# A change to a kernel

A Trainium2 kernel in raw Bass. Each change is traced through the code before it is run; then its result is given, and at the end why.

## The inputs

From the reference program:

~~~python
kernel_name = 'mk_xattn_ffn_d1_seqx_r8_1ece05'
~~~

The reference program's inputs, by name, type and shape:

~~~text
x: float32 [16, 256, 128]
ctx_768: float32 [16, 64, 96]
L0_xattn_Wq: float32 [128, 128]
L0_xattn_bq: float32 [128]
L0_xattn_Wk: float32 [96, 128]
L0_xattn_bk: float32 [128]
L0_xattn_Wv: float32 [96, 128]
L0_xattn_bv: float32 [128]
L0_xattn_Wo: float32 [128, 128]
L0_xattn_bo: float32 [128]
L0_ffn_gate_w: float32 [64, 128]
L0_ffn_gate_bias: float32 [64]
L0_ffn_eg_w: float32 [64, 64, 128]
L0_ffn_eu_w: float32 [64, 64, 128]
L0_ffn_ed_w: float32 [64, 128, 64]
L0_ffn_sg_w: float32 [128, 128]
L0_ffn_su_w: float32 [128, 128]
L0_ffn_sd_w: float32 [128, 128]
~~~

## The kernel

This version passes the check below. Parts that the changes do not touch are left out, as marked.

~~~python
from contextlib import ExitStack
import numpy as np
import concourse.bass as bass
from concourse import mybir
F32 = mybir.dt.float32
BF16 = mybir.dt.bfloat16
I32 = mybir.dt.int32
U32 = mybir.dt.uint32
ALU = mybir.AluOpType
ACT = mybir.ActivationFunctionType
AX = mybir.AxisListType
P = 128
B = 16
TPB = 2
TOK = TPB * P
KV = 64
D = 128
DC = 96
NH = 16
DH = D // NH
HP = NH // 2
VW = 2 * (DH + 1)
E = 64
INTER = 64
G = 8
TOPK = 6
QUAD = 4
SLOTS = 4
PAGES = E + B * TOK * TOPK // P
NQ = PAGES // QUAD
CODE, EXPERT, WEIGHT = D, D + 1, D + 2
PC = D + 3
FILL = B * TOK * TOPK // P // B
FIRST_FILL = PAGES % FILL
FILLS = PAGES // FILL
FILLS_AHEAD = 1 + (E - FIRST_FILL) // FILL + 1
NO_CODE = 1000000
SCALE = 1.0 / float(np.sqrt(DH))
EPS = 1e-5
BIG = 3.0e38
TAKEN = -1.0e38
ROUTE_STEPS = 20
PLACE_STEPS = 21
NCONST = 9
MADE = 12
def build(nc, x, ctx_rows, wq, bq, wk, bk, wv, bv, wo, bo, gate_w, gate_bias, eg, eu, ed, sg, su, sd, out, pages, results):
    with ExitStack() as ctx:
        def sb(name, shape, dt=F32):
            return ctx.enter_context(nc.sbuf_tensor(name, shape, dt))
        def ps(name, cols):
            return ctx.enter_context(nc.psum_tensor(name, [P, cols], F32))
        def sem(name):
            return ctx.enter_context(nc.semaphore(name))
        bank_s = [ps(f"bank_s{j}", 1024) for j in range(TPB)]
        bank_q = ps("bank_q", 512)
        bank_o = ps("bank_o", 512)
        bank_r = ps("bank_r", 512)
        bank_w = ps("bank_w", 512)
        xt_ps = [bank_s[0][:, i * 512:(i + 1) * 512] for i in range(2)]
        gu_ps = [bank_s[1][:, i * 512:(i + 1) * 512] for i in range(2)]
        w_gu = sb("w_gu", [P, E, 2 * INTER])
        w_d = sb("w_d", [INTER, E, D])
        sg_t = sb("sg_t", [D, P])
# ... lines 64 to 67 left out
        ident = sb("ident", [P, P])
        before = sb("before", [P, P])
        before_h = sb("before_h", [P, P], BF16)
        ones_h = sb("ones_h", [P, P], BF16)
        head_mask = sb("head_mask", [P, NH])
        iota_e = sb("iota_e", [P, E])
        zeros = sb("zeros", [P, E])
        wq_s = sb("wq_s", [D, D])
        wk_s = sb("wk_s", [DC, D])
# ... lines 77 to 79 left out
        bqs_s = sb("bqs_s", [D, 1])
# ... lines 81 to 99 left out
        xn = sb("xn", [P, TPB, D])
        xn_t = sb("xn_t", [P, TOK])
        ctx_t = sb("ctx_t", [DC, P])
        q_t = sb("q_t", [P, TOK])
        k_t = sb("k_t", [P, KV])
        k_exp = sb("k_exp", [P, NH, KV])
        v_all = sb("v_all", [P, B, HP, VW])
        mx = sb("mx", [P, TPB, NH])
        minus_max = sb("minus_max", [P, NH])
        p_s = sb("p_s", [P, TPB, NH * KV])
        p_t = sb("p_t", [P, TPB, HP * P])
        rsum = sb("rsum", [P, TPB * NH])
        o_s = sb("o_s", [P, TPB * NH, DH])
        o_t = sb("o_t", [P, TOK])
# ... lines 114 to 162 left out
        values_zeroed = sem("values_zeroed")
        silu_loaded = sem("silu_loaded")
        zeroed, made, halved, empty_ready = sem("zeroed"), sem("made"), sem("halved"), sem("empty_ready")
        dve_made, bvrep_ready, bias_done, bias_ready = sem("dve_made"), sem("bvrep_ready"), sem("bias_done"), sem("bias_ready")
# ... lines 167 to 169 left out
        xc_ready, xn_ready, xt_done, xts_ready = sem("xc_ready"), sem("xn_ready"), sem("xt_done"), sem("xts_ready")
        qkv_done, k_ready, q_ready = sem("qkv_done"), sem("k_ready"), sem("q_ready")
        kexp_ready, vblk_ready = sem("kexp_ready"), sem("vblk_ready")
        negated = sem("negated")
        scores_done, mx_done, shifted, p_ready = sem("scores_done"), sem("mx_done"), sem("shifted"), sem("p_ready")
        pt_done, pt_ready, pv_done = sem("pt_done"), sem("pt_ready"), sem("pv_done")
        rsum_done, o_ready, ot_done, ot_ready = sem("rsum_done"), sem("o_ready"), sem("ot_done"), sem("ot_ready")
        wo_done, x2_done = sem("wo_done"), sem("x2_done")
        x2c_ready, xn2_ready, x2t_done, x2t_ready = sem("x2c_ready"), sem("xn2_ready"), sem("x2t_done"), sem("x2t_ready")
# ... lines 179 to 199 left out
        def line(ap):
            return ap.rearrange("(a n) -> a n", a=1)
        def col(ap):
            return ap.rearrange("(p a) -> p a", a=1)
        def stages(b):
            return 0 <= b + 2 < B, b + 1 < B, 0 <= b < B, 1 <= b <= B, 2 <= b <= B + 1, 3 <= b
        def phase1(body):
            for b in range(-1, 4):
                body(b, b % 2)
            return range(4, B - 4, 2), range(B - 4, B + 3)
# ... lines 210 to 212 left out
            def load_ctx(b):
                for half in range(2):
                    sp.dma_start(ctx_s[half * KV:(half + 1) * KV, :], ctx_rows[bass.ds(b, 1), :, :].rearrange(
                        "a s d -> (a s) d")).then_inc(ctx_in, 16)
# ... lines 217 to 223 left out
            def prefill(k):
                sp.wait_ge(prefilled, 16 * (k + 1))
                sp.dma_start(fill_v[bass.ds(k, 1), :, :].rearrange("k p c -> (k p) c"),
                             empty[:, :, :].rearrange("p r c -> p (r c)")).then_inc(prefilled, 16)
# ... lines 228 to 283 left out
        def _(pool):
# ... lines 285 to 297 left out
            pool.affine_select(out=head_mask[:, :], in_=head_mask[:, :], compare_op=ALU.is_ge, fill=0.0, base=0,
                               pattern=[[-DH, NH]], channel_multiplier=1).then_inc(halved, 1)
            pool.wait_ge(halved, 1)
            pool.affine_select(out=head_mask[:, :], in_=head_mask[:, :], compare_op=ALU.is_ge, fill=0.0, base=DH - 1,
                               pattern=[[DH, NH]], channel_multiplier=-1).then_inc(made, 1)
            pool.iota(iota_e[:, :], [[1, E]], base=0, channel_multiplier=0,
                      allow_small_or_imprecise_dtypes=True).then_inc(made, 1)
            pool.iota(base2[:, :], [[P, E]], base=2 * P, channel_multiplier=0,
                      allow_small_or_imprecise_dtypes=True).then_inc(made, 1)
            for t in range(TPB):
                pool.iota(payload[t][:, :, CODE].bitcast(I32), [[1, TOPK]], base=t * P * TOPK - TOK * TOPK,
                          channel_multiplier=TOPK).then_inc(made, 1)
            pool.memset(v_all[:, :, :, :], 0.0).then_inc(values_zeroed, 1)
            def inverse_deviations(b, side, first, after):
                part = slice(first, after)
                pool.tensor_tensor(ve[:, part], mv[:, part, 1], eps_s[:, part], ALU.add).then_inc(ve_done, 1)
                pool.wait_ge(ve_done, b + 3)
                pool.tensor_tensor(rstd[side][:, part], ve[:, part], minus_half[:, part], ALU.pow).then_inc(rstd_done, 1)
            def centre(n, dst, part, centred):
                pool.tensor_tensor(dst[:, :, :], xb[:, bass.ds(TPB * n, TPB), :], mv[:, part, 0:1].to_broadcast([P, TPB, D]),
                                   ALU.subtract).then_inc(centred, 1)
            of_x, of_x2 = slice(0, TPB), slice(TPB, 2 * TPB)
            def expand_k(n):
                pool.wait_ge(k_ready, n + 1)
                pool.tensor_tensor(k_exp[:, :, :], k_t[:, :].unsqueeze(1).to_broadcast([P, NH, KV]),
                                   head_mask[:, :].unsqueeze(2).to_broadcast([P, NH, KV]),
                                   ALU.mult).then_inc(kexp_ready, 1)
            def wait_payload(n, t):
                pool.wait_ge(place_ready, TPB * n + t + 1)
                pool.wait_ge(payload_x, TPB * n + t + 1)
                pool.wait_ge(prefilled, 16 * (n + FILLS_AHEAD))
            def scatter(t, ks=range(TOPK)):
                for k in ks:
                    pool.indirect_dma_start(out=pages[:, :], out_offset=bass.IndirectOffsetOnAxis(
                        ap=place_i[t][:, k:k + 1], axis=0), in_=payload[t][:, k, :],
                        in_offset=None).then_inc(scattered[t], 16)
            def body(b, side):
                s0, s1, s2, so, s3, s4 = stages(b)
                if s3:
                    pool.wait_ge(mv2_done, TPB * (b - 1))
                    if not isinstance(b, int) or b >= 4:
                        pool.wait_ge(payload_x, TPB * (b - 3))
                    centre(b - 2, xn2[side], of_x2, x2c_ready)
                if s0:
                    pool.wait_ge(mv1_done, TPB * (b + 3))
                    pool.wait_ge(xt_done, b + 2)
                if s0 or s3:
                    inverse_deviations(b, side, 0 if s0 else TPB, 2 * TPB if s3 else TPB)
                if s3:
                    pool.wait_ge(rstd_done, b + 3)
                    pool.wait_ge(x2c_ready, b - 1)
                    pool.tensor_tensor(xn2[side][:, :, :], xn2[side][:, :, :],
                                       rstd[side][:, of_x2].unsqueeze(2).to_broadcast([P, TPB, D]), ALU.mult).then_inc(xn2_ready, TPB)
                if s0:
                    centre(b + 2, xn, of_x, xc_ready)
                if s1:
                    expand_k(b + 1)
                if s4:
                    wait_payload(b - 3, 0)
                    scatter(0)
                    wait_payload(b - 3, 1)
                    scatter(1)
            pool.wait_ge(mv1_done, TPB)
            inverse_deviations(-2, 0, 0, TPB)
            centre(0, xn, of_x, xc_ready)
            loop, last = phase1(body)
# ... lines 364 to 368 left out
            def quads(i):
                for j in range(SLOTS):
# ... lines 371 to 373 left out
                    for g in range(QUAD):
                        pool.indirect_dma_start(out=results[:, :], out_offset=bass.IndirectOffsetOnAxis(
                            ap=codes[j][:, g:g + 1], axis=0), in_=y_s[j][:, g, :], in_offset=None,
                            bounds_check=B * TOK * TOPK - 1, oob_is_err=False).then_inc(y_out[j], 16)
            for i in range(0, NQ // SLOTS):
                quads(i)
        @block.scalar
        def _(act):
            def copy(dst, src):
                return act.activation(dst, src, ACT.Copy)
            def transposed_x(n):
                act.wait_ge(xt_done, n + 1)
                copy(xn_t[:, :], bank_q[:, 0:TOK]).then_inc(xts_ready, 1)
                copy(ctx_t[:, :], bank_q[0:DC, TOK:TOK + P]).then_inc(xts_ready, 1)
            def evacuate_qk(n):
                act.wait_ge(qkv_done, n + 1)
                act.activation(k_t[:, :], bank_q[:, TOK:TOK + KV], ACT.Identity, bias=bk_s[:, 0:1]).then_inc(k_ready, 1)
                act.activation(q_t[:, :], bank_q[:, 0:TOK], ACT.Identity, bias=bqs_s[:, 0:1], scale=SCALE).then_inc(q_ready, 1)
            def transposed_x2(n):
                act.wait_ge(x2t_done, n + 1)
                copy(x2_t[:, :], bank_r[:, 0:TOK]).then_inc(x2t_ready, 1)
                copy(x_all[:, bass.ds(n * TOK, TOK)], bank_r[:, 0:TOK]).then_inc(x2t_ready, 1)
            def exps(b, j):
                if j == 0:
                    act.wait_ge(shifted, b + 1)
                    act.activation(p_s[:, j, :], p_s[:, j, :], ACT.Exp).then_inc(p_ready, 1)
                else:
                    act.wait_ge(negated, b + 1)
                    for h in range(NH):
                        part = slice(h * KV, (h + 1) * KV)
                        last = act.activation(p_s[:, j, part], bank_s[j][:, part], ACT.Exp, bias=minus_max[:, h:h + 1])
                    last.then_inc(p_ready, 1)
            def copy_pt(b, j):
                act.wait_ge(pt_done, TPB * b + j + 1)
                copy(p_t[:, j, :], bank_s[j][:, :]).then_inc(pt_ready, 1)
            def sigmoid_exp(n):
                act.wait_ge(logit_done, n + 1)
                act.activation(sig[:, :, :].rearrange("p t e -> p (t e)"), bank_r[:, TOK:TOK + TPB * E], ACT.Exp,
                               scale=-1.0).then_inc(sig_ready, 1)
            def evacuate_v(n):
                for h in range(2):
                    rows = slice(h * KV, (h + 1) * KV)
                    copy(v_all[rows, bass.ds(n, 1), :, h * (DH + 1):h * (DH + 1) + DH].rearrange("p b a d -> p (b a) d"),
                         bank_q[rows, TOK + KV:TOK + KV + D].rearrange("p (a h d) -> p a h d", h=2, d=DH)[
                             :, :, h, :]).then_inc(vblk_ready, 1)
            def scale_x(n, side):
                act.wait_ge(xc_ready, n + 1)
                for t in range(TPB):
                    act.activation(xn[:, t, :], xn[:, t, :], ACT.Identity, scale=rstd[side][:, t:t + 1]).then_inc(xn_ready, 1)
            def copy_ranks(n):
                act.wait_ge(ranks_done, n + 1)
                act.wait_ge(placed, PLACE_STEPS * TPB * n)
                copy(ranks[:, :, :, :].rearrange("p a t e -> p (a t e)"), bank_r[:, 0:TOK]).then_inc(ranks_ready, 1)
            def fill_payload(n, side, t):
                act.wait_ge(xn2_ready, TPB * n + t + 1)
                act.wait_ge(scattered[t], 16 * TOPK * n)
                copy(payload[t][:, :, 0:D], xn2[side][:, t, :].unsqueeze(1).to_broadcast([P, TOPK, D])).then_inc(payload_x, 1)
            def gate_up_weights(w):
                act.wait_ge(wgu_done, w + 2)
                copy(w_gu[:, bass.ds(4 * w, 4), :].rearrange("p e (u i) -> p u e i", u=2),
                     bank_w[:, :].rearrange("p (u e i) -> p u e i", u=2, e=4)).then_inc(wgu_ready, 1)
            def down_weights(w):
                act.wait_ge(wd_done, w + 2)
                for a in range(2):
                    copy(w_d[:, bass.ds(4 * w, 4), :].rearrange("p (j a) h -> p j a h", a=2)[:, :, a, :],
                         bank_w[a * INTER:(a + 1) * INTER, 0:2 * P].rearrange("p (j h) -> p j h", j=2)).then_inc(wd_ready, 1)
            def body(b, side):
                s0, s1, s2, so, s3, s4 = stages(b)
                if s1:
                    transposed_x(b + 1)
                if s4:
                    copy_ranks(b - 3)
                    fill_payload(b - 3, 1 - side, 0)
                if s2:
                    exps(b, 0)
                if s1:
                    evacuate_qk(b + 1)
                if s2:
                    exps(b, 1)
                if s3:
                    transposed_x2(b - 2)
                if so:
                    act.wait_ge(ot_done, b)
                    copy(o_t[:, :], bank_o[:, 0:TOK]).then_inc(ot_ready, 1)
                if s3:
                    sigmoid_exp(b - 2)
                if s2:
                    copy_pt(b, 0)
                if s1:
                    evacuate_v(b + 1)
                if s4:
                    fill_payload(b - 3, 1 - side, 1)
                if s2:
                    copy_pt(b, 1)
                if s0:
                    scale_x(b + 2, side)
                if s2:
                    gate_up_weights(b)
                    down_weights(b)
            act.wait_ge(gwt_done, 1)
            copy(gw_t[:, :], bank_r[:, 0:E]).then_inc(gwt_ready, 1)
            scale_x(0, 0)
            act.wait_ge(dve_made, 2)
            act.wait_ge(const_in, 16 * NCONST)
            act.wait_ge(wgu_done, 1)
            copy(sg_t[:, :], bank_w[:, 0:P]).then_inc(wgu_ready, 1)
            copy(su_t[:, :], bank_w[:, P:2 * P]).then_inc(wgu_ready, 1)
            act.wait_ge(wd_done, 1)
            copy(sd_t[:, :], bank_w[:, 0:P]).then_inc(wd_ready, 2)
            loop, last = phase1(body)
            for b in range(loop.start, loop.stop, loop.step):
# ... lines 485 to 488 left out
            def page_x(q, j):
                act.wait_ge(pxt_done, q + 1)
                copy(pxt[j % 2][:, :], xt_ps[j % 2]).then_inc(pxt_ready, 1)
# ... lines 492 to 525 left out
            def store(n):
                act.wait_ge(summed, n + 1)
                act.dma_start(out_v[:, bass.ds(n * TPB, TPB), :], xb[:, bass.ds(n * TPB, TPB), :]).then_inc(out_done, 16)
            for n in range(0, B):
                store(n)
        @block.vector
        def _(dve):
# ... lines 533 to 537 left out
            dve.memset(ones_h[:, :], 1.0)
            for g in range(QUAD):
                dve.memset(digit[:, g:g + 1], float(E ** g))
            dve.memset(next_page[1][:, :], float(E)).then_inc(dve_made, 1)
            def x_tile(i):
                return xb[:, bass.ds(i, 1), :].rearrange("p t h -> p (t h)")
            def stats(n, t, st, st_done):
                dve.bn_stats(st[:, t, :], x_tile(TPB * n + t)).then_inc(st_done, 1)
            def aggregate(st, mv, mv_done):
                for t in range(TPB):
                    dve.bn_aggr(mv[:, t, :], st[:, t, :]).then_inc(mv_done, 1)
            def maxima(b, j):
                dve.wait_ge(scores_done, TPB * b + j + 1)
                dve.tensor_reduce(mx[:, j, :], bank_s[j][:, :].rearrange("p (h k) -> p h k", k=KV), AX.X,
                                  ALU.max).then_inc(mx_done, 1)
            def shift(b):
                dve.wait_ge(mx_done, TPB * b + 1)
                dve.tensor_tensor(p_s[:, 0, :].rearrange("p (h k) -> p h k", k=KV),
                                  bank_s[0][:, :].rearrange("p (h k) -> p h k", k=KV),
                                  mx[:, 0, :].unsqueeze(2).to_broadcast([P, NH, KV]), ALU.subtract).then_inc(shifted, 1)
            def negate(b):
                dve.wait_ge(mx_done, TPB * (b + 1))
                dve.tensor_scalar(minus_max[:, :], mx[:, 1, :], -1.0, None, ALU.mult).then_inc(negated, 1)
            def routing(n, fillers):
                at = {}
                def chained(name, ins):
                    at[name] = len(at) + 1
                    ins.then_inc(route, 1)
                def after(name):
                    dve.wait_ge(route, n * ROUTE_STEPS + at[name])
                def filler():
                    if fillers:
                        fillers.pop(0)()
# ... lines 571 to 621 left out
                def chained(name, ins):
                    at[name] = len(at) + 1
                    ins.then_inc(placed, 1)
                def after(name):
                    dve.wait_ge(placed, base + at[name])
# ... lines 627 to 661 left out
                    chained(("pick", k), dve.scalar_tensor_tensor(
                        out=picked[:, k, :], in0=iota_e[:, :], scalar=expert_f[t][:, k:k + 1], in1=row[:, :],
                        op0=ALU.is_equal, op1=ALU.mult, accum_out=place[t][:, k:k + 1]))
                assert len(at) == PLACE_STEPS
            def places_to_int(n, t):
                dve.wait_ge(placed, PLACE_STEPS * (TPB * n + t + 1))
                dve.tensor_copy(place_i[t][:, :], place[t][:, :]).then_inc(place_ready, 1)
            pv = bank_o[:, 0:TPB * HP * VW].rearrange("p (h e) -> p h e", e=DH + 1)
            def sum_inverse(b):
                dve.wait_ge(pv_done, b + 1)
                dve.reciprocal(rsum[:, :], pv[:, :, DH]).then_inc(rsum_done, 1)
            def divide_by_sum(b):
                dve.wait_ge(rsum_done, b + 1)
                dve.tensor_tensor(o_s[:, :, :], pv[:, :, 0:DH], rsum[:, :].unsqueeze(2).to_broadcast([P, TPB * NH, DH]),
                                  ALU.mult).then_inc(o_ready, 1)
            def add_attention(b):
                dve.wait_ge(wo_done, b + 1)
                xt = xb[:, bass.ds(TPB * b, TPB), :]
                dve.tensor_tensor(xt, bank_o[:, TOK:2 * TOK].rearrange("p (t h) -> p t h", h=D), xt, ALU.add).then_inc(x2_done, 1)
            def residual_stats(n):
                for t in range(TPB):
                    stats(n, t, st2, st2_done)
            def first_stats(n, t):
                if t == 0:
                    dve.wait_ge(mv1_done, TPB * n)
                stats(n, t, st1, st1_done)
            def body(b, side):
                s0, s1, s2, so, s3, s4 = stages(b)
                if s3:
                    dve.wait_ge(x2_done, b - 1)
                if s2:
                    maxima(b, 0)
                if s3:
                    residual_stats(b - 2)
                    dve.wait_ge(st2_done, TPB * (b - 1))
                    dve.wait_ge(rstd_done, b + 2)
                if s0:
                    dve.wait_ge(st1_done, TPB * (b + 3))
                    dve.wait_ge(xc_ready, b + 2)
                if s2:
                    shift(b)
                    maxima(b, 1)
                if s3:
                    aggregate(st2, mv2, mv2_done)
                if s0:
                    aggregate(st1, mv1, mv1_done)
                if s2:
                    negate(b)
                if s4:
                    find_places(b - 3, 0)
                if so:
                    sum_inverse(b - 1)
                if s4:
                    places_to_int(b - 3, 0)
                if so:
                    divide_by_sum(b - 1)
                if s4:
                    find_places(b - 3, 1)
                nothing = lambda: None
                fillers = [(lambda: places_to_int(b - 3, 1)) if s4 else nothing, nothing,
                           (lambda: add_attention(b - 1)) if so else nothing, nothing]
                if not isinstance(b, int) or b + 3 < B:
                    fillers += [lambda: first_stats(b + 3, 0), nothing, lambda: first_stats(b + 3, 1)]
                if s3:
                    routing(b - 2, fillers)
                for step in fillers:
                    step()
# ... lines 729 to 734 left out
            dve.wait_ge(const_in, 16 * NCONST)
            dve.tensor_scalar(bqs_s[:, :], bq_s[:, :], SCALE, None, ALU.mult).then_inc(dve_made, 1)
            dve.tensor_scalar(bv_rep[:, :], wo_s[:, :], 0.0, bv_s[:, 0:1], ALU.mult, ALU.add).then_inc(bvrep_ready, 1)
            dve.wait_ge(bias_done, 1)
            dve.tensor_tensor(bias_s[:, :], bank_o[:, 0:D], bo_s[:, :], ALU.add).then_inc(bias_ready, 1)
            dve.wait_ge(values_zeroed, 1)
            dve.memset(v_all[0:KV, :, :, DH:DH + 1], 1.0)
            dve.memset(v_all[KV:P, :, :, VW - 1:VW], 1.0)
            dve.wait_ge(x_rest, 16)
            dve.wait_ge(mv1_done, TPB)
            for t in range(TPB):
# ... lines 746 to 752 left out
            def pack_experts(i, j, n):
                dve.wait_ge(page_in[j], 16 * (i + 1))
                if not (isinstance(n, int) and n == 0):
                    dve.wait_ge(packed, n)
                dve.tensor_tensor(digits[:, :], pg[j][0:1, :, EXPERT].bitcast(I32), digit[:, :], ALU.mult).then_inc(digits_done, 1)
                dve.wait_ge(digits_done, n + 1)
                with nc.allow_low_precision(reason="whole numbers below 2 ** 24 are exact in float32"):
                    dve.tensor_reduce(expert_i[j][:, :], digits[:, :], AX.X, ALU.add).then_inc(packed, 1)
            def quads(i, first, last):
                for j in range(SLOTS):
# ... lines 763 to 807 left out
        def _(pe):
            def transposes(outs, ins, done):
                for o, i in zip(outs, ins):
                    k = i.shape[0]
                    last = pe.transpose(o, i, ident[0:k, 0:k])
                last.then_inc(done, 1)
            def mm(dst, w, v):
                return pe.matmul(dst, w, v, start=True, stop=True)
            def transpose_x(n):
                pe.wait_ge(xn_ready, TPB * (n + 1))
                pe.wait_ge(ctx_in, 32 * (n + 1))
                pe.wait_ge(q_ready, n)
                pe.wait_ge(vblk_ready, 2 * n)
                transposes([bank_q[:, t * P:(t + 1) * P] for t in range(TPB)] + [bank_q[0:DC, TOK:TOK + P]],
                           [xn[:, t, :] for t in range(TPB)] + [ctx_s[:, :]], xt_done)
            def project(n):
                pe.wait_ge(xts_ready, 2 * (n + 1))
                mm(bank_q[:, 0:TOK], wq_s[:, :], xn_t[:, :])
                mm(bank_q[:, TOK:TOK + KV], wk_s[:, :], ctx_t[:, 0:KV])
                mm(bank_q[:, TOK + KV:TOK + KV + D], ctx_t[:, :], wv_s[:, :]).then_inc(qkv_done, 1)
            def transpose_x2(n, side):
                pe.wait_ge(xn2_ready, TPB * (n + 1))
                pe.wait_ge(ranks_ready, n)
                transposes([bank_r[:, t * P:(t + 1) * P] for t in range(TPB)], [xn2[side][:, t, :] for t in range(TPB)], x2t_done)
            def logits(n):
                pe.wait_ge(x2t_ready, 2 * (n + 1))
                for t in range(TPB):
                    last = mm(bank_r[:, TOK + t * E:TOK + (t + 1) * E], x2_t[:, t * P:(t + 1) * P], gw_t[:, :])
                last.then_inc(logit_done, 1)
            def count_choosers(n):
                pe.wait_ge(chosen_ready, n + 1)
                m = chosen[:, :, :].rearrange("p t e -> p (t e)")
                mm(bank_r[:, 0:TPB * E], before_h[:, :], m)
                mm(bank_r[:, TPB * E:2 * TPB * E], ones_h[:, :], m).then_inc(ranks_done, 1)
            def gate_up_weights(w, slots):
                pe.wait_ge(raw_in, 48 * (w + 1))
                pe.wait_ge(wd_ready, 2 * w)
                transposes([bank_w[:, i * P:(i + 1) * P] for i in range(len(slots))], [raw_w[:, s, :] for s in slots], wgu_done)
            def down_weights(w):
                pe.wait_ge(wgu_ready, w + 2)
                transposes([bank_w[:, i * P:(i + 1) * P] for i in range(2)], [raw_w[:, 4 + i, :] for i in range(2)], wd_done)
            def scores(b, j):
                pe.wait_ge(q_ready, b + 1)
                pe.wait_ge(kexp_ready, b + 1)
                if not (isinstance(b, int) and b == 0):
                    pe.wait_ge(pt_ready, TPB * (b - 1) + j + 1)
                for half in range(2):
                    last = mm(bank_s[j][:, half * 512:(half + 1) * 512], q_t[:, j * P:(j + 1) * P],
                              k_exp[:, half * HP:(half + 1) * HP, :].rearrange("p h k -> p (h k)"))
                last.then_inc(scores_done, 1)
            def transpose_p(b, j):
                pe.wait_ge(p_ready, TPB * b + j + 1)
                transposes([bank_s[j][:, a * P:(a + 1) * P] for a in range(HP)],
                           [p_s[:, j, a * P:(a + 1) * P] for a in range(HP)], pt_done)
            def values(b, j):
                pe.wait_ge(pt_ready, TPB * b + j + 1)
                for a in range(HP):
                    at = (j * HP + a) * VW
                    last = mm(bank_o[:, at:at + VW], p_t[:, j, a * P:(a + 1) * P],
                              v_all[:, bass.ds(b, 1), a, :].rearrange("p b d -> p (b d)"))
                return last
            def body(b, side):
                s0, s1, s2, so, s3, s4 = stages(b)
                if s1:
                    transpose_x(b + 1)
                if s4:
                    count_choosers(b - 3)
                if so:
                    pe.wait_ge(vblk_ready, 2 * b)
                    pe.wait_ge(x2_done, b - 1)
                    values(b - 1, 0)
                if s1:
                    project(b + 1)
                if so:
                    values(b - 1, 1).then_inc(pv_done, 1)
                if s3:
                    transpose_x2(b - 2, side)
                if so:
                    pe.wait_ge(o_ready, b)
                    o_flat = o_s[:, :, :].rearrange("p h d -> p (h d)")
                    transposes([bank_o[:, t * P:(t + 1) * P] for t in range(TPB)],
                               [o_flat[:, t * P:(t + 1) * P] for t in range(TPB)], ot_done)
                if s2:
                    transpose_p(b, 0)
                if s3:
                    logits(b - 2)
                if so:
                    pe.wait_ge(ot_ready, b)
                    for t in range(TPB):
                        y = bank_o[:, TOK + t * D:TOK + (t + 1) * D]
                        pe.matmul(y, ident[:, :], bias_s[:, :], start=True, stop=False)
                        last = pe.matmul(y, o_t[:, t * P:(t + 1) * P], wo_s[:, :], start=False, stop=True)
                    last.then_inc(wo_done, 1)
                if s2:
                    transpose_p(b, 1)
                if s1:
                    scores(b + 1, 0)
                    scores(b + 1, 1)
                if s2:
                    gate_up_weights(b + 1, (0, 1, 2, 3))
                    down_weights(b + 1)
# ... lines 909 to 911 left out
            pe.wait_ge(bvrep_ready, 1)
            mm(bank_o[:, 0:D], bv_rep[:, :], wo_s[:, :]).then_inc(bias_done, 1)
            gate_up_weights(0, (0, 2))
            pe.wait_ge(wgu_ready, 2)
# ... lines 916 to 924 left out
            def page_x(i, j):
                pe.wait_ge(page_in[j], 16 * (i + 1))
                transposes([xt_ps[j % 2][:, g * P:(g + 1) * P] for g in range(QUAD)], [pg[j][:, g, 0:D] for g in range(QUAD)],
                           pxt_done)
# ... lines 929 to 944 left out
            def down(q, j, e, first):
                pe.wait_ge(ht_ready, q + 1)
                if not first:
                    pe.wait_ge(y_ready, q)
                for g in range(QUAD):
                    last = mm(bank_o[:, g * D:(g + 1) * D], h_t[j % 2][:, g, :],
                              w_d[:, bass.ds(e[g], 1), :].rearrange("p e h -> p (e h)"))
                last.then_inc(y_done, 1)
            def quads(i, first, last):
# ... lines 954 to 956 left out
                for j in range(SLOTS):
# ... lines 958 to 962 left out
                    if j == 1:
                        pe.wait_ge(sh_silu, i + 1)
                        mm(bank_r[:, TOK:2 * TOK], su_t[:, :], x_all[:, cols]).then_inc(sh_up, 1)
                    if j + 1 < SLOTS:
                        page_x(i, j + 1)
# ... lines 968 to 980 left out
                    end = mm(bank_w[:, t * D:(t + 1) * D], sh_h[:, t * P:(t + 1) * P], sd_t[:, :])
                end.then_inc(sh_done, 1)
                down(q + SLOTS - 1, SLOTS - 1, e[SLOTS - 1], False)
            pe.wait_ge(pt_ready, TPB * B)
            pe.wait_ge(x2_done, B)
            pe.wait_ge(ranks_ready, B)
            pe.wait_ge(wd_ready, 2 * (B + 1))
# ... lines 988 to 993 left out
INPUTS = ["x", "ctx_768", "L0_xattn_Wq", "L0_xattn_bq", "L0_xattn_Wk", "L0_xattn_bk", "L0_xattn_Wv", "L0_xattn_bv",
          "L0_xattn_Wo", "L0_xattn_bo", "L0_ffn_gate_w", "L0_ffn_gate_bias", "L0_ffn_eg_w", "L0_ffn_eu_w",
          "L0_ffn_ed_w", "L0_ffn_sg_w", "L0_ffn_su_w", "L0_ffn_sd_w"]
def kernel(**inputs):
# ... lines 998 to 1001 left out
    for name in INPUTS:
        a = np.ascontiguousarray(inputs[name])
        arrays[f"in_{name}"] = a
        args.append(nc.dram_tensor(f"in_{name}", a.shape, mybir.dt.from_np(a.dtype), kind="ExternalInput").ap())
    args.append(nc.dram_tensor("out_x", (B, TOK, D), F32, kind="ExternalOutput").ap())
    args.append(nc.dram_tensor("pages", (PAGES * P, PC), F32, kind="Internal").ap())
    args.append(nc.dram_tensor("results", (B * TOK * TOPK, D), F32, kind="Internal").ap())
# ... lines 1009 to 1011 left out
~~~

## The check

Each version is built for the chip and then run in the instruction-level simulator with its race detector on. The run must end, and the outputs must be finite and agree with the reference within bounds. A version can fail by a data race, a semaphore race, a deadlock, NaN or inf, wrong values, a read of memory that it has not written, or a refusal by the build. The simulator fills memory that was never written with NaN and refuses most reads of bytes that still belong to an earlier tile.

## Change 1, to the kernel above

~~~diff
--- before.py
+++ after.py
@@ -19,7 +19,10 @@
 NH = 16
 DH = D // NH
 HP = NH // 2
-VW = 2 * (DH + 1)
+VW = 32
+RG = 4
+HR = NH // RG
+CHUNK = 2 * TOK
 E = 64
 INTER = 64
 G = 8
@@ -51,13 +54,14 @@
             return ctx.enter_context(nc.psum_tensor(name, [P, cols], F32))
         def sem(name):
             return ctx.enter_context(nc.semaphore(name))
-        bank_s = [ps(f"bank_s{j}", 1024) for j in range(TPB)]
+        bank_s = ps("bank_s", RG * CHUNK)
         bank_q = ps("bank_q", 512)
         bank_o = ps("bank_o", 512)
         bank_r = ps("bank_r", 512)
         bank_w = ps("bank_w", 512)
-        xt_ps = [bank_s[0][:, i * 512:(i + 1) * 512] for i in range(2)]
-        gu_ps = [bank_s[1][:, i * 512:(i + 1) * 512] for i in range(2)]
+        chunk = [bank_s[:, c * CHUNK:(c + 1) * CHUNK] for c in range(RG)]
+        xt_ps = [bank_s[:, i * 512:(i + 1) * 512] for i in range(2)]
+        gu_ps = [bank_s[:, i * 512:(i + 1) * 512] for i in range(2, 4)]
         w_gu = sb("w_gu", [P, E, 2 * INTER])
         w_d = sb("w_d", [INTER, E, D])
         sg_t = sb("sg_t", [D, P])
@@ -70,6 +74,8 @@
         before_h = sb("before_h", [P, P], BF16)
         ones_h = sb("ones_h", [P, P], BF16)
         head_mask = sb("head_mask", [P, NH])
+        mask_r = sb("mask_r", [P, HR])
+        pick = sb("pick", [P, HR, KV])
         iota_e = sb("iota_e", [P, E])
         zeros = sb("zeros", [P, E])
         wq_s = sb("wq_s", [D, D])
@@ -100,14 +106,14 @@
         xn = sb("xn", [P, TPB, D])
         xn_t = sb("xn_t", [P, TOK])
         ctx_t = sb("ctx_t", [DC, P])
-        q_t = sb("q_t", [P, TOK])
+        q_t = [sb(f"q_t{i}", [P, TOK]) for i in range(2)]
         k_t = sb("k_t", [P, KV])
-        k_exp = sb("k_exp", [P, NH, KV])
-        v_all = sb("v_all", [P, B, HP, VW])
-        mx = sb("mx", [P, TPB, NH])
-        minus_max = sb("minus_max", [P, NH])
-        p_s = sb("p_s", [P, TPB, NH * KV])
-        p_t = sb("p_t", [P, TPB, HP * P])
+        k_exp = [sb(f"k_exp{i}", [P, HR * KV]) for i in range(2)]
+        v_s = [sb(f"v_s{i}", [P, HP, VW]) for i in range(2)]
+        minus_max = sb("minus_max", [P, TPB, P])
+        minus_max_t = sb("minus_max_t", [P, TOK])
+        p_t = sb("p_t", [P, RG, CHUNK])
+        o_raw = sb("o_raw", [P, 2, TOK])
         rsum = sb("rsum", [P, TPB * NH])
         o_s = sb("o_s", [P, TPB * NH, DH])
         o_t = sb("o_t", [P, TOK])
@@ -170,9 +176,9 @@
         xc_ready, xn_ready, xt_done, xts_ready = sem("xc_ready"), sem("xn_ready"), sem("xt_done"), sem("xts_ready")
         qkv_done, k_ready, q_ready = sem("qkv_done"), sem("k_ready"), sem("q_ready")
         kexp_ready, vblk_ready = sem("kexp_ready"), sem("vblk_ready")
-        negated = sem("negated")
-        scores_done, mx_done, shifted, p_ready = sem("scores_done"), sem("mx_done"), sem("shifted"), sem("p_ready")
-        pt_done, pt_ready, pv_done = sem("pt_done"), sem("pt_ready"), sem("pv_done")
+        scores_done, mx_done, mxt_done, mxt_ready = sem("scores_done"), sem("mx_done"), sem("mxt_done"), sem("mxt_ready")
+        chunk_done, p_ready, pv_done = sem("chunk_done"), sem("p_ready"), sem("pv_done")
+        raw_ready, back_done = sem("raw_ready"), sem("back_done")
         rsum_done, o_ready, ot_done, ot_ready = sem("rsum_done"), sem("o_ready"), sem("ot_done"), sem("ot_ready")
         wo_done, x2_done = sem("wo_done"), sem("x2_done")
         x2c_ready, xn2_ready, x2t_done, x2t_ready = sem("x2c_ready"), sem("xn2_ready"), sem("x2t_done"), sem("x2t_ready")
@@ -307,7 +313,8 @@
             for t in range(TPB):
                 pool.iota(payload[t][:, :, CODE].bitcast(I32), [[1, TOPK]], base=t * P * TOPK - TOK * TOPK,
                           channel_multiplier=TOPK).then_inc(made, 1)
-            pool.memset(v_all[:, :, :, :], 0.0).then_inc(values_zeroed, 1)
+            for i in range(2):
+                pool.memset(v_s[i][:, :, :], 0.0).then_inc(values_zeroed, 1)
             def inverse_deviations(b, side, first, after):
                 part = slice(first, after)
                 pool.tensor_tensor(ve[:, part], mv[:, part, 1], eps_s[:, part], ALU.add).then_inc(ve_done, 1)
@@ -319,8 +326,9 @@
             of_x, of_x2 = slice(0, TPB), slice(TPB, 2 * TPB)
             def expand_k(n):
                 pool.wait_ge(k_ready, n + 1)
-                pool.tensor_tensor(k_exp[:, :, :], k_t[:, :].unsqueeze(1).to_broadcast([P, NH, KV]),
-                                   head_mask[:, :].unsqueeze(2).to_broadcast([P, NH, KV]),
+                pool.tensor_tensor(k_exp[n % 2][:, :].rearrange("p (h k) -> p h k", k=KV),
+                                   k_t[:, :].unsqueeze(1).to_broadcast([P, HR, KV]),
+                                   mask_r[:, :].unsqueeze(2).to_broadcast([P, HR, KV]),
                                    ALU.mult).then_inc(kexp_ready, 1)
             def wait_payload(n, t):
                 pool.wait_ge(place_ready, TPB * n + t + 1)
@@ -357,6 +365,7 @@
                     scatter(0)
                     wait_payload(b - 3, 1)
                     scatter(1)
+            pool.wait_ge(dve_made, 1)
             pool.wait_ge(mv1_done, TPB)
             inverse_deviations(-2, 0, 0, TPB)
             centre(0, xn, of_x, xc_ready)
@@ -388,32 +397,33 @@
             def evacuate_qk(n):
                 act.wait_ge(qkv_done, n + 1)
                 act.activation(k_t[:, :], bank_q[:, TOK:TOK + KV], ACT.Identity, bias=bk_s[:, 0:1]).then_inc(k_ready, 1)
-                act.activation(q_t[:, :], bank_q[:, 0:TOK], ACT.Identity, bias=bqs_s[:, 0:1], scale=SCALE).then_inc(q_ready, 1)
+                act.activation(q_t[n % 2][:, :], bank_q[:, 0:TOK], ACT.Identity, bias=bqs_s[:, 0:1], scale=SCALE).then_inc(q_ready, 1)
             def transposed_x2(n):
                 act.wait_ge(x2t_done, n + 1)
                 copy(x2_t[:, :], bank_r[:, 0:TOK]).then_inc(x2t_ready, 1)
                 copy(x_all[:, bass.ds(n * TOK, TOK)], bank_r[:, 0:TOK]).then_inc(x2t_ready, 1)
-            def exps(b, j):
-                if j == 0:
-                    act.wait_ge(shifted, b + 1)
-                    act.activation(p_s[:, j, :], p_s[:, j, :], ACT.Exp).then_inc(p_ready, 1)
-                else:
-                    act.wait_ge(negated, b + 1)
-                    for h in range(NH):
-                        part = slice(h * KV, (h + 1) * KV)
-                        last = act.activation(p_s[:, j, part], bank_s[j][:, part], ACT.Exp, bias=minus_max[:, h:h + 1])
-                    last.then_inc(p_ready, 1)
-            def copy_pt(b, j):
-                act.wait_ge(pt_done, TPB * b + j + 1)
-                copy(p_t[:, j, :], bank_s[j][:, :]).then_inc(pt_ready, 1)
+            def transposed_max(b):
+                act.wait_ge(mxt_done, b + 1)
+                copy(minus_max_t[:, :], bank_s[:, RG * CHUNK - TOK:]).then_inc(mxt_ready, 1)
+            def exps(b):
+                if b > 0:
+                    act.wait_ge(pv_done, b)
+                for c in range(RG):
+                    act.wait_ge(chunk_done, RG * b + c + 1)
+                    act.activation(p_t[:, c, :], chunk[c], ACT.Exp).then_inc(p_ready, 1)
+            def copy_raw(b):
+                act.wait_ge(pv_done, b + 1)
+                copy(o_raw[:, :, :].rearrange("p s q -> p (s q)"), bank_o[:, :]).then_inc(raw_ready, 1)
             def sigmoid_exp(n):
                 act.wait_ge(logit_done, n + 1)
                 act.activation(sig[:, :, :].rearrange("p t e -> p (t e)"), bank_r[:, TOK:TOK + TPB * E], ACT.Exp,
                                scale=-1.0).then_inc(sig_ready, 1)
             def evacuate_v(n):
+                if n > 1:
+                    act.wait_ge(pv_done, n - 1)
                 for h in range(2):
                     rows = slice(h * KV, (h + 1) * KV)
-                    copy(v_all[rows, bass.ds(n, 1), :, h * (DH + 1):h * (DH + 1) + DH].rearrange("p b a d -> p (b a) d"),
+                    copy(v_s[n % 2][rows, :, h * (DH + 1):h * (DH + 1) + DH],
                          bank_q[rows, TOK + KV:TOK + KV + D].rearrange("p (a h d) -> p a h d", h=2, d=DH)[
                              :, :, h, :]).then_inc(vblk_ready, 1)
             def scale_x(n, side):
@@ -441,30 +451,29 @@
                 s0, s1, s2, so, s3, s4 = stages(b)
                 if s1:
                     transposed_x(b + 1)
+                if so:
+                    copy_raw(b - 1)
+                if s2:
+                    transposed_max(b)
                 if s4:
                     copy_ranks(b - 3)
-                    fill_payload(b - 3, 1 - side, 0)
-                if s2:
-                    exps(b, 0)
                 if s1:
                     evacuate_qk(b + 1)
                 if s2:
-                    exps(b, 1)
-                if s3:
-                    transposed_x2(b - 2)
+                    exps(b)
+                if s4:
+                    fill_payload(b - 3, 1 - side, 0)
                 if so:
                     act.wait_ge(ot_done, b)
                     copy(o_t[:, :], bank_o[:, 0:TOK]).then_inc(ot_ready, 1)
                 if s3:
-                    sigmoid_exp(b - 2)
-                if s2:
-                    copy_pt(b, 0)
+                    transposed_x2(b - 2)
                 if s1:
                     evacuate_v(b + 1)
+                if s3:
+                    sigmoid_exp(b - 2)
                 if s4:
                     fill_payload(b - 3, 1 - side, 1)
-                if s2:
-                    copy_pt(b, 1)
                 if s0:
                     scale_x(b + 2, side)
                 if s2:
@@ -538,6 +547,11 @@
             dve.memset(ones_h[:, :], 1.0)
             for g in range(QUAD):
                 dve.memset(digit[:, g:g + 1], float(E ** g))
+            dve.memset(minus_max[:, :, :], 0.0)
+            for r in range(RG):
+                rows = slice(r * VW, (r + 1) * VW)
+                dve.tensor_copy(pick[rows, :, :], ident[rows, r * VW:r * VW + HR].unsqueeze(2).to_broadcast([VW, HR, KV]))
+            dve.tensor_reduce(mask_r[:, :], head_mask[:, :].rearrange("p (r i) -> p i r", r=RG), AX.X, ALU.add)
             dve.memset(next_page[1][:, :], float(E)).then_inc(dve_made, 1)
             def x_tile(i):
                 return xb[:, bass.ds(i, 1), :].rearrange("p t h -> p (t h)")
@@ -547,17 +561,9 @@
                 for t in range(TPB):
                     dve.bn_aggr(mv[:, t, :], st[:, t, :]).then_inc(mv_done, 1)
             def maxima(b, j):
-                dve.wait_ge(scores_done, TPB * b + j + 1)
-                dve.tensor_reduce(mx[:, j, :], bank_s[j][:, :].rearrange("p (h k) -> p h k", k=KV), AX.X,
-                                  ALU.max).then_inc(mx_done, 1)
-            def shift(b):
-                dve.wait_ge(mx_done, TPB * b + 1)
-                dve.tensor_tensor(p_s[:, 0, :].rearrange("p (h k) -> p h k", k=KV),
-                                  bank_s[0][:, :].rearrange("p (h k) -> p h k", k=KV),
-                                  mx[:, 0, :].unsqueeze(2).to_broadcast([P, NH, KV]), ALU.subtract).then_inc(shifted, 1)
-            def negate(b):
-                dve.wait_ge(mx_done, TPB * (b + 1))
-                dve.tensor_scalar(minus_max[:, :], mx[:, 1, :], -1.0, None, ALU.mult).then_inc(negated, 1)
+                dve.tensor_reduce(minus_max[:, j, :].rearrange("p (r i) -> p r i", r=RG)[:, :, 0:HR],
+                                  bank_s[:, :].rearrange("p (r t i k) -> p r t i k", r=RG, t=TPB, k=KV)[:, :, j, :, :], AX.X,
+                                  ALU.max, negate=True).then_inc(mx_done, 1)
             def routing(n, fillers):
                 at = {}
                 def chained(name, ins):
@@ -666,13 +672,14 @@
             def places_to_int(n, t):
                 dve.wait_ge(placed, PLACE_STEPS * (TPB * n + t + 1))
                 dve.tensor_copy(place_i[t][:, :], place[t][:, :]).then_inc(place_ready, 1)
-            pv = bank_o[:, 0:TPB * HP * VW].rearrange("p (h e) -> p h e", e=DH + 1)
+            pv = bank_o[:, :].rearrange("p (a e) -> p a e", e=VW)[:, :, 0:2 * (DH + 1)].rearrange("p a (v e) -> p a v e", e=DH + 1)
             def sum_inverse(b):
-                dve.wait_ge(pv_done, b + 1)
-                dve.reciprocal(rsum[:, :], pv[:, :, DH]).then_inc(rsum_done, 1)
+                dve.wait_ge(back_done, b + 1)
+                dve.reciprocal(rsum[:, :].rearrange("p (a v) -> p a v", v=2), pv[:, :, :, DH]).then_inc(rsum_done, 1)
             def divide_by_sum(b):
                 dve.wait_ge(rsum_done, b + 1)
-                dve.tensor_tensor(o_s[:, :, :], pv[:, :, 0:DH], rsum[:, :].unsqueeze(2).to_broadcast([P, TPB * NH, DH]),
+                dve.tensor_tensor(o_s[:, :, :].rearrange("p (a v) d -> p a v d", v=2), pv[:, :, :, 0:DH],
+                                  rsum[:, :].rearrange("p (a v) -> p a v", v=2).unsqueeze(3).to_broadcast([P, TPB * HP, 2, DH]),
                                   ALU.mult).then_inc(o_ready, 1)
             def add_attention(b):
                 dve.wait_ge(wo_done, b + 1)
@@ -687,26 +694,22 @@
                 stats(n, t, st1, st1_done)
             def body(b, side):
                 s0, s1, s2, so, s3, s4 = stages(b)
+                if s2:
+                    for j in range(TPB):
+                        dve.wait_ge(scores_done, TPB * b + j + 1)
+                        maxima(b, j)
                 if s3:
                     dve.wait_ge(x2_done, b - 1)
-                if s2:
-                    maxima(b, 0)
-                if s3:
                     residual_stats(b - 2)
                     dve.wait_ge(st2_done, TPB * (b - 1))
                     dve.wait_ge(rstd_done, b + 2)
                 if s0:
                     dve.wait_ge(st1_done, TPB * (b + 3))
                     dve.wait_ge(xc_ready, b + 2)
-                if s2:
-                    shift(b)
-                    maxima(b, 1)
                 if s3:
                     aggregate(st2, mv2, mv2_done)
                 if s0:
                     aggregate(st1, mv1, mv1_done)
-                if s2:
-                    negate(b)
                 if s4:
                     find_places(b - 3, 0)
                 if so:
@@ -737,9 +740,10 @@
             dve.tensor_scalar(bv_rep[:, :], wo_s[:, :], 0.0, bv_s[:, 0:1], ALU.mult, ALU.add).then_inc(bvrep_ready, 1)
             dve.wait_ge(bias_done, 1)
             dve.tensor_tensor(bias_s[:, :], bank_o[:, 0:D], bo_s[:, :], ALU.add).then_inc(bias_ready, 1)
-            dve.wait_ge(values_zeroed, 1)
-            dve.memset(v_all[0:KV, :, :, DH:DH + 1], 1.0)
-            dve.memset(v_all[KV:P, :, :, VW - 1:VW], 1.0)
+            dve.wait_ge(values_zeroed, 2)
+            for i in range(2):
+                dve.memset(v_s[i][0:KV, :, DH:DH + 1], 1.0)
+                dve.memset(v_s[i][KV:P, :, 2 * DH + 1:2 * DH + 2], 1.0)
             dve.wait_ge(x_rest, 16)
             dve.wait_ge(mv1_done, TPB)
             for t in range(TPB):
@@ -846,51 +850,79 @@
             def down_weights(w):
                 pe.wait_ge(wgu_ready, w + 2)
                 transposes([bank_w[:, i * P:(i + 1) * P] for i in range(2)], [raw_w[:, 4 + i, :] for i in range(2)], wd_done)
-            def scores(b, j):
+            def scores(b):
                 pe.wait_ge(q_ready, b + 1)
                 pe.wait_ge(kexp_ready, b + 1)
-                if not (isinstance(b, int) and b == 0):
-                    pe.wait_ge(pt_ready, TPB * (b - 1) + j + 1)
-                for half in range(2):
-                    last = mm(bank_s[j][:, half * 512:(half + 1) * 512], q_t[:, j * P:(j + 1) * P],
-                              k_exp[:, half * HP:(half + 1) * HP, :].rearrange("p h k -> p (h k)"))
-                last.then_inc(scores_done, 1)
-            def transpose_p(b, j):
-                pe.wait_ge(p_ready, TPB * b + j + 1)
-                transposes([bank_s[j][:, a * P:(a + 1) * P] for a in range(HP)],
-                           [p_s[:, j, a * P:(a + 1) * P] for a in range(HP)], pt_done)
-            def values(b, j):
-                pe.wait_ge(pt_ready, TPB * b + j + 1)
+                if b > 0:
+                    pe.wait_ge(p_ready, RG * b)
+                for j in range(TPB):
+                    for r in range(RG):
+                        rows = slice(r * VW, (r + 1) * VW)
+                        last = mm(chunk[r][:, j * TOK:(j + 1) * TOK], q_t[b % 2][rows, j * P:(j + 1) * P], k_exp[b % 2][rows, :])
+                    last.then_inc(scores_done, 1)
+            def transpose_max(b):
+                pe.wait_ge(mx_done, TPB * (b + 1))
+                transposes([bank_s[:, RG * CHUNK - TOK + t * P:RG * CHUNK - TOK + (t + 1) * P] for t in range(TPB)],
+                           [minus_max[:, t, :] for t in range(TPB)], mxt_done)
+            def products(b, c, u):
+                rows = slice(c * VW, (c + 1) * VW)
+                pe.matmul(chunk[c][:, u * TOK:(u + 1) * TOK], k_exp[b % 2][rows, u * P:(u + 1) * P], q_t[b % 2][rows, :],
+                          start=True, stop=False)
+            def less_max(c, u):
+                rows = slice(c * VW, (c + 1) * VW)
+                return pe.matmul(chunk[c][:, u * TOK:(u + 1) * TOK], pick[rows, 2 * u:2 * u + 2, :].rearrange("p v k -> p (v k)"),
+                                 minus_max_t[rows, :], start=False, stop=True)
+            def shifted_scores(b):
+                for u in range(2):
+                    for c in range(RG - 1):
+                        products(b, c, u)
+                pe.wait_ge(mxt_ready, b + 1)
+                for u in range(2):
+                    products(b, RG - 1, u)
+                for c in range(RG):
+                    less_max(c, 0)
+                for c in range(RG):
+                    less_max(c, 1).then_inc(chunk_done, 1)
+            def values(b):
+                pe.wait_ge(p_ready, RG * (b + 1))
                 for a in range(HP):
-                    at = (j * HP + a) * VW
-                    last = mm(bank_o[:, at:at + VW], p_t[:, j, a * P:(a + 1) * P],
-                              v_all[:, bass.ds(b, 1), a, :].rearrange("p b d -> p (b d)"))
-                return last
+                    j, half = a % RG, a // RG
+                    last = mm(bank_o[j * VW:(j + 1) * VW, half * TOK:(half + 1) * TOK], v_s[b % 2][:, a, :],
+                              p_t[:, a // 2, (a % 2) * TOK:(a % 2 + 1) * TOK])
+                last.then_inc(pv_done, 1)
+            def transpose_back(b):
+                pe.wait_ge(raw_ready, b + 1)
+                transposes([bank_o[:, i * P:(i + 1) * P] for i in range(2 * TPB)],
+                           [o_raw[:, i % 2, (i // 2) * P:(i // 2 + 1) * P] for i in range(2 * TPB)], back_done)
             def body(b, side):
                 s0, s1, s2, so, s3, s4 = stages(b)
                 if s1:
                     transpose_x(b + 1)
+                if so:
+                    pe.wait_ge(vblk_ready, 2 * b)
+                    if b > 1:
+                        pe.wait_ge(x2_done, b - 1)
+                    values(b - 1)
+                if s2:
+                    transpose_max(b)
                 if s4:
                     count_choosers(b - 3)
-                if so:
-                    pe.wait_ge(vblk_ready, 2 * b)
-                    pe.wait_ge(x2_done, b - 1)
-                    values(b - 1, 0)
                 if s1:
                     project(b + 1)
+                if s2:
+                    shifted_scores(b)
                 if so:
-                    values(b - 1, 1).then_inc(pv_done, 1)
+                    transpose_back(b - 1)
                 if s3:
                     transpose_x2(b - 2, side)
+                    logits(b - 2)
                 if so:
                     pe.wait_ge(o_ready, b)
                     o_flat = o_s[:, :, :].rearrange("p h d -> p (h d)")
                     transposes([bank_o[:, t * P:(t + 1) * P] for t in range(TPB)],
                                [o_flat[:, t * P:(t + 1) * P] for t in range(TPB)], ot_done)
-                if s2:
-                    transpose_p(b, 0)
-                if s3:
-                    logits(b - 2)
+                if s1:
+                    scores(b + 1)
                 if so:
                     pe.wait_ge(ot_ready, b)
                     for t in range(TPB):
@@ -898,11 +930,6 @@
                         pe.matmul(y, ident[:, :], bias_s[:, :], start=True, stop=False)
                         last = pe.matmul(y, o_t[:, t * P:(t + 1) * P], wo_s[:, :], start=False, stop=True)
                     last.then_inc(wo_done, 1)
-                if s2:
-                    transpose_p(b, 1)
-                if s1:
-                    scores(b + 1, 0)
-                    scores(b + 1, 1)
                 if s2:
                     gate_up_weights(b + 1, (0, 1, 2, 3))
                     down_weights(b + 1)
@@ -981,7 +1008,7 @@
                     end = mm(bank_w[:, t * D:(t + 1) * D], sh_h[:, t * P:(t + 1) * P], sd_t[:, :])
                 end.then_inc(sh_done, 1)
                 down(q + SLOTS - 1, SLOTS - 1, e[SLOTS - 1], False)
-            pe.wait_ge(pt_ready, TPB * B)
+            pe.wait_ge(p_ready, RG * B)
             pe.wait_ge(x2_done, B)
             pe.wait_ge(ranks_ready, B)
             pe.wait_ge(wd_ready, 2 * (B + 1))
~~~

### Trace

1. Hunks in order.
- Constants: VW becomes 32; RG=4, HR=4 and CHUNK=512 are new.
- PSUM: `bank_s` becomes one tensor of 2048 columns, `chunk[c]` is one bank each; `xt_ps` and `gu_ps` are re-cut from it.
- SBUF: `mask_r`, `pick`, two `q_t`, two `k_exp`, two `v_s`, `minus_max`, `minus_max_t`, `p_t`, `o_raw`; `v_all`, `mx` and `p_s` go.
- Semaphores: `mxt_done`, `mxt_ready`, `chunk_done`, `raw_ready`, `back_done` come in; `negated`, `shifted`, `pt_done`, `pt_ready` go.
- Pool: two memsets of `v_s`, `expand_k` with `mask_r`, a wait on `dve_made`.
- ACT: `transposed_max`, `exps`, `copy_raw`, `evacuate_v` with a `pv_done` wait, and a new body order.
- DVE: preamble makes `pick` and `mask_r`; `maxima` negates; `pv` has a new view; body reordered.
- PE: `scores`, `transpose_max`, `shifted_scores`, `values`, `transpose_back`, a new body order, and a final wait on `p_ready`.

2. PSUM space. `bank_s` is 2048 fp32 columns, 8 KiB, four banks. `bank_q`, `bank_o`, `bank_r` and `bank_w` take one each. The sum is eight banks, which fits. `xt_ps` takes banks 0 and 1, `gu_ps` banks 2 and 3, as before.

3. Masks. `head_mask[p,h]` is 1 for h = p//8. The view "p (r i) -> p i r" gives `mask_r[p,i]` = 1 where (p//8)%4 == i. `pick[rows]` is 1 where p − 32r == i. Row 32r+i of `minus_max_t` holds the negated maximum of head 4r+i, since `maxima` writes `[:, :, 0:HR]` in blocks of 32. The arithmetic agrees. Whether DVE waits for `head_mask` and `ident` first lies in left-out lines. Pool reads `mask_r` after `pool.wait_ge(dve_made, 1)`, whose increment follows the reduce on DVE.

4. `v_s` setup. Pool increments `values_zeroed` twice and DVE waits for 2, then writes ones at columns 8 and 17. `evacuate_v` writes 0:8 and 9:17. Columns 18:32 stay zero. The two sides are reused for n>1 under `act.wait_ge(pv_done, n - 1)`, so batch n−2 has been consumed. This holds.

5. `scores(0)` against `maxima(0, 0)`. PE loops j=0 over r=0..3, one 256-column product in each of banks 0..3, and increments `scores_done` to 1. It then writes columns 256:512 of the same four banks for j=1. DVE runs `dve.wait_ge(scores_done, TPB * b + j + 1)`, that is 1, then reads columns 0:256 of all four banks. Does anything hold j=1 back until that read ends? No wait stands between the two j trips. The bytes are disjoint, but bank and quadrant are shared. The Trainium skill on PSUM says that a TensorE write and a VectorE read of one bank and quadrant at once collide even on disjoint columns. This is a possible conflict, dependent on the times of both engines.

6. `transpose_max` waits `mx_done` for both tiles, then writes bank 3 columns 256:512. ACT copies that slice while PE writes banks 0..2 only; the bank 3 products follow `pe.wait_ge(mxt_ready, b + 1)`. That order is sound.

7. Accumulation in `shifted_scores`. For c=0, `products(b, 0, 0)` has `start=True` on columns 0:256, then `products(b, 0, 1)` has `start=True` on 256:512 of the same bank. Only afterwards comes `less_max(0, 0)` with `start=False`. Is the first group still marked written? The Trainium skill on PSUM states that a first matmul clears the bits of the whole bank on the quadrants written. So columns 0:256 have clear bits and `less_max(c, 0)` overwrites the products with the negated maximum alone. The exponentials for u=0 no longer depend on the key, so those heads average the values uniformly. On the chip that is a wrong-value fault.

8. `exps`. ACT waits `chunk_done` RG*b+c+1; each `less_max(c, 1)` increments once, 4 per batch. ACT reads bank c while PE writes later banks. `p_t` is reused after `pv_done` ≥ b. `scores(b)` waits `p_ready` ≥ 4b, 4 at b=1. Counts agree.

9. `values`. Output partitions 32j and 256 columns of `bank_o`; a=0..7 covers four column tiles and two halves, each group complete in itself. `p_t[:, a // 2, (a % 2) * TOK:...]` matches heads 2a and 2a+1. `copy_raw` follows `pv_done`, `transpose_back` follows `raw_ready`, `sum_inverse` follows `back_done`. For b=1 no `x2_done` wait is needed, for the earlier reader of `bank_o` is the bias add; its join to PE lies in left-out lines.

10. Order of `logits` against the transposes of `o_s`. At b=2, `stages(2)` gives so and s3 both true. On PE: `transpose_x2(b - 2, side)`, `logits(b - 2)`, then the block `pe.wait_ge(o_ready, b)` with its transposes that increment `ot_done`. `logits(0)` begins with `pe.wait_ge(x2t_ready, 2 * (n + 1))`, so `x2t_ready` ≥ 2. Who raises it? Only the two copies in `transposed_x2(0)` on ACT.

11. ACT body at b=2: `exps(2)`, then `act.wait_ge(ot_done, b)`, that is 2, the copy to `o_t`, and only then `transposed_x2(b - 2)`. `ot_done` gets one increment per PE body with so: 1 at b=1, and the second at b=2, after `logits(0)`. Could an earlier body have run `transposed_x2(0)`? s3 first holds at b=2, so no. PE waits for ACT's `x2t_ready`, and ACT waits for PE's `ot_done`.

12. Could other progress break the cycle? Both engines take their waits in program order. Before the change, ACT ran `transposed_x2` ahead of the `ot_done` wait, and PE ran `logits` after the `ot_done` transposes; both orders are now turned round. At b=1 s3 is false, so the first trip with so passes and the stop comes at b=2. DVE goes on only to its own waits on PE and ACT. The cycle holds on every schedule.

13. Later places. `scores(3)` and the expert phase are never reached, so the final `pe.wait_ge(p_ready, RG * B)` plays no part.

14. Ranking. The cycle at b=2 is certain on every schedule and leaves no output to compare. The bank overlap of step 5 arises earlier, at b=0, but depends on the times of the two engines and is on disjoint columns; it is the main alternative. The forecast is a deadlock between `logits(0)` on PE and the `ot_done` wait on ACT.

Verdict before the run: it deadlocks (chance of passing: 2 in 100).

### Result

The version failed with a data race.

~~~text
PsumBankConflict: PSUM bank conflict (core 0): DVE READ(bank_s) and the earlier PE WRITE(bank_s) both use PSUM bank 0, partitions 0-31, and nothing orders them: the earlier instruction is PE instruction #16 and engine DVE is only synchronized with PE instructions through #15.
Prior Instruction I-6861 :  PE Matmult out=[dt.float32@bank_s_set+256:[[2048, 128], [1, 256]]] in=[dt.float32@k_exp0_set:[[256, 32], [1, 256]], dt.float32@q_t0_set+128:[[256, 32], [1, 128]]] start_tensor_calc=True stop_tensor_calc=True tile_size=(32, 128) tile_position=(0, 0) 
Current Instruction I-3829 : DVE TensorReduce wait:S[scores_done]>=1 out=[dt.float32@minus_max_set:[[256, 128], [32, 4], [1, 4]]] in=[dt.float32@bank_s_set:[[2048, 128], [512, 4], [64, 4], [1, 64]]] op=AluOpType.max axis=AxisListType.X negate=True  update:S[mx_done]++1
~~~

## Trying a fix

Step 5: PE #16 is the matmul for `j = 1` into `bank_s` columns 256:512, and `scores_done` ≥ 1 synchronizes DVE only through #15. The DVE wait must count both tiles. The cleared bits of step 7 and the cycle of steps 10 to 12 also hold, and get a new group order and a later `logits` here.

~~~diff
--- before.py
+++ after.py
@@ -697,5 +697,5 @@
                 if s2:
                     for j in range(TPB):
-                        dve.wait_ge(scores_done, TPB * b + j + 1)
+                        dve.wait_ge(scores_done, TPB * (b + 1))
                         maxima(b, j)
                 if s3:
@@ -877,11 +877,11 @@
                     for c in range(RG - 1):
                         products(b, c, u)
-                pe.wait_ge(mxt_ready, b + 1)
-                for u in range(2):
+                    if u == 0:
+                        pe.wait_ge(mxt_ready, b + 1)
                     products(b, RG - 1, u)
-                for c in range(RG):
-                    less_max(c, 0)
-                for c in range(RG):
-                    less_max(c, 1).then_inc(chunk_done, 1)
+                    for c in range(RG):
+                        last = less_max(c, u)
+                        if u == 1:
+                            last.then_inc(chunk_done, 1)
             def values(b):
                 pe.wait_ge(p_ready, RG * (b + 1))
@@ -916,5 +916,4 @@
                 if s3:
                     transpose_x2(b - 2, side)
-                    logits(b - 2)
                 if so:
                     pe.wait_ge(o_ready, b)
@@ -922,4 +921,6 @@
                     transposes([bank_o[:, t * P:(t + 1) * P] for t in range(TPB)],
                                [o_flat[:, t * P:(t + 1) * P] for t in range(TPB)], ot_done)
+                if s3:
+                    logits(b - 2)
                 if s1:
                     scores(b + 1)
~~~

Both score tiles end before DVE reads any bank. Each bank then finishes group `u = 0` before `u = 1` starts, and `chunk_done` still rises four times a batch. PE raises `ot_done` before `logits` waits for `x2t_ready`, so ACT can reach `transposed_x2`. No space is added. The remaining risk is a join in left-out lines that the new body orders no longer supply; the printed waits otherwise close, so a pass is likelier than not. Chance of passing: 80 in 100.

The patched version passed the check.

The pass shows that the four hunks, which make three repairs, together satisfy the check; none was tested alone, and the patched version was not run on a chip. The larger count in the DVE wait cures the race. A PE wait on `mx_done` for tile 0 before the j=1 matmuls would order the pair too, but not as the bodies stand: PE would wait in `scores(b + 1)` ahead of the matmuls that raise `wo_done`, and DVE waits for `wo_done` before its next `maxima`, a deadlock. The patch gives up reading tile 0 during the j=1 matmuls, and its new group order gives up issuing the u=1 products of banks 0 to 2 before `mxt_ready`. The cycle could also be mended on ACT, by putting `transposed_x2` ahead of the `ot_done` wait.

## Why change 1 failed

The deciding rule, in the message and in the Trainium skill on PSUM, is bank and quadrant, not bytes. In the starting kernel each j had its own `bank_s[j]`, so `maxima(b, 0)` and the j=1 matmuls used different banks. On a chip harm comes wherever the two streams overlap: `PSUM_COLLISION`, status 1004, and wrong data. That overlap is likely but not run.

The trace in hindsight. Step 14 went wrong. Step 5 had the right lines, banks and rule, yet step 14 called the overlap something that "depends on the times of the two engines and is on disjoint columns" and put a later deadlock above it. The race detector needs no actual overlap: the message objects that "nothing orders them". Step 5's own finding, "No wait stands between the two j trips", was therefore enough; its closing words, "dependent on the times of both engines", hold for a chip but not for this check. The pair also stands at b=0, while the cycle needs b=2.

The cycle of steps 10 to 12 follows from the printed waits, and the bits cleared in step 7 from the printed order of the matmuls and their `start` flags. No run showed either, since the race ended the first simulation and the patched version has neither fault.

To carry over. When a change spreads one tile's PSUM scores over banks that the next tile also writes, check that every matmul into the banks and quadrants being read is ordered before the read or after it, whichever columns it writes. Under a race detector, an unordered pair in an early trip outranks a certain deadlock in a later one.
